# A change to a kernel

A Trainium2 kernel in raw Bass. Each change is traced through the code before it is run; then its result is given, and at the end why.

## The inputs

From the reference program:

~~~python
kernel_name = 'mk_gnn_resnorm_d4_gnn_r32_6cab62'
~~~

The reference program's inputs, by name, type and shape:

~~~text
x: float32 [3125, 16]
src: int32 [103125]
dst: int32 [103125]
edge_attr_16: float32 [103125, 16]
edge_type_8: int32 [103125]
edge_type_90: int32 [103125]
edge_weight: float32 [103125]
L0_gnn_weight: float32 [16]
L0_gnn_self_loop_weight: float32 []
L1_gnn_W_l: float32 [16, 16]
L1_gnn_b_l: float32 [16]
L1_gnn_W_r: float32 [16, 16]
L2_gnn_edge_emb: float32 [8, 256]
L2_gnn_w_ih: float32 [48, 16]
L2_gnn_w_hh: float32 [48, 16]
L2_gnn_b_ih: float32 [48]
L2_gnn_b_hh: float32 [48]
L3_gnn_Ws: float32 [16, 16]
L3_gnn_Wa: float32 [1, 48]
L3_gnn_weight: float32 [30, 16, 16]
L3_gnn_w_comp: float32 [90, 30]
~~~

## The kernel

This version passes the check below. Parts that the changes do not touch are left out, as marked.

~~~python
import concourse.bass as bass
from concourse import mybir
from contextlib import ExitStack
NODES, EDGES, D = 3125, 103125, 16
P = 128
HI = -(-NODES // P)
GROUPS = 5
BLOCKS = HI // GROUPS
SPAN = BLOCKS * P
PADDED = HI * P
TILES = -(-EDGES // P)
WHOLE = EDGES // P
LAST = EDGES - WHOLE * P
T = 13
BATCHES = TILES // T
TURNS = BATCHES // 2
TYPES, RELS, BASES = 8, 90, 30
PARTS = 3
ROW3 = D + 1
CUT = 30
STACK = P // D
STACKS = -(-TILES // STACK)
FULL_STACKS = WHOLE // STACK
PIECES = [(0, 14), (14, 42), (42, 66), (66, STACKS)]
PIECE_BANK = [4, 5, 4, 4]
EARLY = PIECES[0][1]
LATE = PIECES[1][1]
STAGES = 8
ROW_GROUPS, GROUP_ROWS = 4, 32
QUADS = -(-HI // ROW_GROUPS)
EPS = 1e-5
WEIGHTS = 13
ROUND = float(3 << 22)
GD = GROUPS * D
DUOS = (T + 1) // 2
W = 8
SLOTS = T * W
PAIR = HI * W
BAND = P + W
STEP2 = -(-NODES * 2 * P * T // EDGES)
STEP1 = STEP2 // 2
MARGIN = (P - STEP1) // 2
SPREAD = MARGIN + PADDED + 1
PICKING = (0, 2, 3)
BY_DMA = {0: (4, 4), 2: (4, 5), 3: (6, 6)}
PICKS = {n: [T - k for k in by_slot] for n, by_slot in BY_DMA.items()}
PICKED = max(max(n) for n in PICKS.values())
TYPED = max(PICKS[3])
KEPT = max(PICKS[2])
PICK_BANKS = {0: 2, 2: 2, 3: 2}
PICK_BUFFERS = {0: 2, 2: 2, 3: 1}
PICK_STEP = {0: 86, 2: 86, 3: 86}
# ... lines 53 to 59 stand in the diff
FAR_COLS = [PARTS * D, PARTS * D + 1, PARTS * D, PARTS * 2 * D]
FAR_STRIDE = [256, 256, 256, 512]
FAR_BANKS = [3, 3, 3, 5]
GANGS = [(0, 5), (5, 9), (9, 13)]
class Steps:
    def __init__(self, sem):
        self.sem, self.base, self.at, self.turn = sem, 0, 0, None
    def mark(self, ins):
        ins.then_inc(self.sem, 1)
        self.at += 1
    def value(self):
        return self.base + self.at + (0 if self.turn is None else self.turn)
class Room:
    def __init__(self, region, size):
        self.region, self.size, self.at = region, size, 0
    def cut(self, n, dt=None, wide=1):
        lo, self.at = self.at, self.at + n * wide
        assert self.at <= self.size, (self.at, self.size)
        piece = self.region[:, lo:self.at]
        return piece if dt is None else piece.bitcast(dt)
def gnn_kernel(nc, a, tables, out):
    fp32, bf16, fp16, i32 = mybir.dt.float32, mybir.dt.bfloat16, mybir.dt.float16, mybir.dt.int32
    ALU, ACT, AX = mybir.AluOpType, mybir.ActivationFunctionType, mybir.AxisListType
    assert BATCHES * T == TILES and LATE - EARLY == TURNS - 3 and TURNS * 2 == BATCHES and BLOCKS * GROUPS == HI
    with ExitStack() as ctx:
        def sb(name, shape, dt=fp32):
            return ctx.enter_context(nc.sbuf_tensor(name, shape, dt))
        def sem(name):
            return ctx.enter_context(nc.semaphore(name))
# ... lines 89 to 95 left out
        codes1 = src_codes[:, 0:BATCHES * 2 * DUOS].bitcast(fp16).rearrange("p (b k t) -> p b k t", k=2, t=2 * DUOS)
# ... lines 97 to 99 left out
        slot_code = sb("slot_code", [SLOTS, BATCHES])
# ... lines 101 to 110 left out
        win = sb("win", [SLOTS, 2, P])
        slots = sb("slots", [SLOTS, 2, PARTS * D + 1])
# ... lines 113 to 120 left out
        band_room.at = 0
# ... lines 122 to 126 left out
        slots_wide_room.at = 0
# ... lines 128 to 153 left out
        spread = sb("spread", [P, SPREAD])
        offset, src_a, src_code, src_hi = (spread[:, k * TILES:(k + 1) * TILES] for k in range(4))
# ... lines 156 to 168 left out
        agg = sb("agg", [P, HI, D])
# ... lines 170 to 180 left out
        slot_first = sb("slot_first", [SLOTS, BATCHES], i32)
        slot_start = sb("slot_start", [SLOTS, BATCHES], i32)
# ... lines 183 to 212 left out
        psum = ctx.enter_context(nc.psum_tensor("psum", [P, 8, 512], fp32))
        flat = psum[:].rearrange("p b c -> p (b c)")
# ... lines 215 to 274 left out
        slots_out = sems("slots_out")
# ... lines 276 to 278 left out
        turned_out = sems("turned_out", (2, 3))
        win_ready = sems("win_ready")
        window_ready = sems("window_ready")
        window_taken = sems("window_taken")
# ... lines 283 to 305 left out
        def far_part(layer, lo):
            c = FAR_COLS[layer]
            return far_sums(layer)[:, :, 0:GROUPS * c].rearrange("p j (a c) -> p j a c", a=GROUPS)[:, :, :, lo:lo + D]
# ... lines 309 to 311 left out
        def bank(name):
            return psum[:, 5 + fill_no[name] % 3, :]
        def picked_rows(layer, q):
            at, n, step = 512 * PICK_BANKS[layer] * (q % PICK_BUFFERS[layer]), PICKS[layer][q], PICK_STEP[layer]
            return flat[:, at:at + n * step].rearrange("p (t c) -> p t c", t=n)[:, :, 0:GD]
# ... lines 317 to 321 left out
        def slot_onehot(b):
            return onehot8[:, :, bass.ds(b * T, T)].rearrange("p w t -> p t w")
# ... lines 324 to 331 left out
        def quad(n):
            return psum[:, 4 * (n % 2):4 * (n % 2) + 4, 0:CUT * ROW3]
        block = ctx.enter_context(nc.Block())
        @block.sync
        def _(sp):
# ... lines 337 to 363 left out
            def send(b, q):
                n = PICKS[0][q] * P
                at = b * (T * P) + BY_DMA[0][q] * P
                sp.dma_start(code_all[:, q, 0:n], tables["codes"][bass.ds(at, n)].partition_broadcast(P)).then_inc(code_all_ready[0][q], 16)
            def send_types(b, q):
                n = TYPED * P
                at = b * (T * P) + (BY_DMA[3][q] + TILES) * P
                sp.dma_start(type_all[:, q, 0:n], tables["codes"][bass.ds(at, n)].partition_broadcast(P)).then_inc(code_all_ready[3][q], 16)
            def kept(b, lo, hi):
                return tables["lookups"][bass.ds(b * P, P), :].rearrange("p (j e) -> p j e", j=GROUPS)[:, :, lo * P:hi * P]
# ... lines 374 to 377 left out
            def load_half(b, q, h):
                n = PICKS[2][q]
                lo, hi = ((0, HALF), (HALF, n))[h]
                sp.dma_start(lookup[:, q, :, lo * P:hi * P], kept(b, KEPT - n + lo, KEPT - n + hi)).then_inc(half_loaded[h][q], 16)
# ... lines 382 to 386 left out
            def load_stack(i):
                sp.dma_start(attr[:, bass.ds(i + EARLY, 1), :], a["attr_stacks"][:, bass.ds(i + EARLY, 1), :]).then_inc(loaded["attr"], 16)
# ... lines 389 to 393 left out
            def send_all():
# ... lines 395 to 405 left out
                for q in range(2):
                    keep_lookup(BATCHES - 2 + q, q)
# ... lines 408 to 472 left out
        def _(pool):
# ... lines 474 to 476 left out
            nc.gpsimd.iota(slot_start[:], pattern=[[STEP2, TURNS], [STEP1, 2]], base=-MARGIN,
# ... lines 478 to 485 left out
            def gather(layer):
                width = ROW3 if layer == 3 else D
                with pool.Fori(0, TURNS) as i:
                    for q in range(2):
# ... lines 490 to 494 left out
                        for t in range(BY_DMA[layer][q]):
                            nc.gpsimd.indirect_dma_start(
                                rows[:, q, t, 0:width], None, table_of(layer),
                                bass.IndirectOffsetOnAxis(row_ring[:, q, t:t + 1], 0)).then_inc(gathered[layer][q], 16)
            def far_gather(layer):
                width = ROW3 if layer == 3 else D
                with pool.Fori(0, TILES) as i:
                    pool.wait_ge(far_index_ready, i + (layer * TILES + 1))
                    pool.sem_inc(pool_turn, 1)
                    nc.gpsimd.indirect_dma_start(
                        far_row[:, 0:width], None, table_of(layer),
                        bass.IndirectOffsetOnAxis(far_index[:, 0:1], 0)).then_inc(far_gathered[layer], 16)
# ... lines 507 to 521 left out
        def _(act):
# ... lines 523 to 531 left out
            def clear_spread():
                nc.scalar.copy(spread[:], zeros[:, 0:1].to_broadcast([P, SPREAD])).then_inc(spread_cleared, 1)
            def picking(layer):
                numbers = rows3 if layer == 3 else rows0
                by_dma = BY_DMA[layer]
                act.sem_inc(slots_out[layer], 1)
                if layer >= 2:
                    act.sem_inc(turned_out[layer], 1)
                if layer == 3:
                    act.sem_inc(rows_copied, 2)
                def fill(b, q):
                    nc.scalar.copy(row_ring[:, q, 0:by_dma[q]], numbers[:, bass.ds(b * T, by_dma[q])]).then_inc(ring_ready[layer], 1)
                def take_slots(b, q):
                    act.wait_ge(scattered[layer], b + 3)
                    act.wait_ge(window_ready[layer], b + 1)
                    if layer == 0:
                        nc.scalar.copy(slots[:, q, 0:PARTS * D], psum[0:SLOTS, SLOT_BANK[0], 0:PARTS * D]).then_inc(slots_out[layer], 1)
                    if layer == 2:
                        at = 512 * SLOT_BANK[2]
                        nc.scalar.copy(slots_typed[0:PARTS * D, :].rearrange("c (y t w) -> c t y w", y=TYPES, w=W),
                                       flat[0:PARTS * D, at:at + T * TYPES * W].rearrange("c (t y w) -> c t y w", t=T, w=W)).then_inc(slots_out[layer], 1)
                    if layer == 3:
                        nc.scalar.copy(slots_scored[:].rearrange("d (k t w) -> d t k w", k=2, w=W),
                                       psum[0:D, SLOT_BANK[3], 0:T * 2 * W].rearrange("d (t k w) -> d t k w", t=T, w=W)).then_inc(slots_out[layer], 1)
                def take_mixed(b):
                    act.wait_ge(slots_mixed_ready, b + 1)
                    nc.scalar.copy(slots_mixed[:], psum[:, TURN_BANK, 0:SLOTS]).then_inc(mixed_out, 1)
                def take_turned(b, q):
# ... lines 560 to 562 left out
                    act.wait_ge(window_ready[layer], b + 1)
                    nc.scalar.copy(slots[:, q, 0:OUT_COLS[layer]],
                                   psum[0:SLOTS, TURN_BANK, TURN_AT[layer]:TURN_AT[layer] + OUT_COLS[layer]]).then_inc(turned_out[layer], 1)
                def body(b, q, turn, following, before):
                    par = parts[:, q, :].rearrange("p (t k d) -> p t k d", t=T, k=PARTS)
                    act.wait_ge(gathered[layer][q], turn * (16 * by_dma[q]) + 16 * by_dma[q])
# ... lines 569 to 588 left out
                    if layer >= 2 and before >= 2:
                        take_turned(b - 2, q)
                    if before >= 1:
# ... lines 592 to 605 left out
                for q in range(2):
                    body(BATCHES - 2 + q, q, TURNS - 1, False, 2)
                if layer >= 2:
                    take_turned(BATCHES - 2, 0)
                take_slots(BATCHES - 1, 1)
                if layer >= 2:
                    take_turned(BATCHES - 1, 1)
            def counting():
                act.sem_inc(slots_out[1], 1)
                act.sem_inc(gang_out, 2)
                def take_gang(b, q, k):
                    lo, hi = GANGS[k]
                    act.wait_ge(gang_filled, b * 3 + (k + 7))
                    act.wait_ge(scattered[1], b + 1)
                    nc.scalar.copy(tall[:, q, 0:HI * SLOTS].rearrange("p (h t w) -> p t h w", h=HI, w=W)[:, lo:hi],
                                   gang_sums((q + k) % 2, hi - lo).rearrange("p t (h w) -> p t h w", w=W)).then_inc(gang_out, 1)
                def take_slots(b, q):
                    act.wait_ge(scattered[1], b + 3)
                    act.wait_ge(window_ready[1], b + 1)
                    nc.scalar.copy(slots[:, q, 0:OUT_COLS[1]], psum[0:SLOTS, SLOT_BANK[1], 0:OUT_COLS[1]]).then_inc(slots_out[1], 1)
                def body(b, q, before):
                    take_gang(b, q, 0)
                    if before:
# ... lines 629 to 636 left out
                take_slots(BATCHES - 1, 1)
# ... lines 638 to 681 left out
            def take_scores(k):
                lo, hi = PIECES[k][0] * STACK, min(PIECES[k][1] * STACK, TILES)
                act.wait_ge(attr_filled, k + 1)
                nc.scalar.copy(attr_score[:, lo:hi], psum[:, PIECE_BANK[k], 0:hi - lo]).then_inc(attr_scored, 1)
# ... lines 686 to 725 left out
        def _(dve):
# ... lines 727 to 803 left out
            link(V.tensor_tensor(x_part[2], by_group(square[:]), x_part[1], ALU.subtract))
            def slots_of_edges(lo, hi, link):
                for k in range(W):
                    last = V.tensor_scalar(onehot8[:, k, lo:hi], offset[:, lo:hi], float(k), None, ALU.is_equal)
                link(last)
                dve.sem_inc(slots_known, 1)
            def codes_of_edges(link):
                whole_of(src_hi, P, link)
                by_batch = [t.rearrange("p (b t) -> p b t", t=T) for t in (src_hi, rows0[:], offset)]
                V.memset(codes1[:, :, :, T:2 * DUOS], 0.0)
                V.scalar_tensor_tensor(codes1[:, :, 0, 0:T], by_batch[0], -float(P), by_batch[1], ALU.mult, ALU.add)
                V.scalar_tensor_tensor(codes1[:, :, 1, 0:T], by_batch[0], float(W), by_batch[2], ALU.mult, ALU.add)
                V.scalar_tensor_tensor(typed_slot[:], edge_i["type8"], float(W), offset, ALU.mult, ALU.add)
            def last_of_setup(link):
                V.scalar_tensor_tensor(rows3[:], rows0[:], float(RELS), edge_i["type90"], ALU.mult, ALU.add)
                dve.wait_ge(loaded["weights"], 16 * WEIGHTS)
                V.tensor_tensor(gate_b[:, 0:2 * D], b_ih[:, 0:2 * D], b_hh[:, 0:2 * D], ALU.add)
                V.tensor_copy(gate_b[:, 2 * D:3 * D], b_ih[:, 2 * D:3 * D])
                link(V.tensor_copy(gate_b[:, 3 * D:4 * D], b_hh[:, 2 * D:3 * D]))
                dve.sem_inc(edges_done, 1)
            near, away = Steps(near_step), Steps(far_step)
            def near_link(ins):
                near.mark(ins)
                dve.wait_ge(near.sem, near.value())
            def tiles_of(b, lo=0, hi=T):
                return bass.ds(b * T + lo, hi - lo)
            def make_window(layer, b, q):
                dve.wait_ge(window_ready[layer], b + 1)
                V.tensor_scalar(win[:, q, :], count[0:SLOTS, 0:P], slot_code[:, bass.ds(b, 1)], None,
# ... lines 833 to 841 stand in the diff
                    shape = [P, DUOS, hi - lo, 2]
                    code = codes1[:, bass.ds(b, 1), k, :].rearrange("p b (u t) -> p (b u) t", t=2)
                    last = V.tensor_tensor(edge_onehot[:, q, :, lo:hi, :],
                                           count_twice[:, 0:hi - lo, :].unsqueeze(1).to_broadcast(shape),
# ... lines 846 to 852 stand in the diff
                    for q in range(2):
                        dve.wait_ge(lookup_saved[q], 16 * TURNS)
                    dve.wait_ge(iota_done, 3)
                    make_onehots(0, 0)
                dve.wait_ge(sums_ready, layer + 1)
                def by_bank(t):
# ... lines 859 to 866 stand in the diff
                if layer == 1:
                    near_link(V.tensor_copy(inv_count[:].rearrange("p (b h) -> p b h", b=5), back[:, :, :, c - 1]))
                if layer == 3:
                    near_link(V.tensor_copy(by_bank(agg2[:]), back[:, :, :, D:2 * D]))
                dve.sem_inc(sums_taken, 1)
            def picking(layer):
                by_dma = BY_DMA[layer]
                lookups = {0: range(BLOCKS), 2: (), 3: (BLOCKS,)}[layer]
                if layer:
                    near_link(V.tensor_copy(x_part[0], by_group(x)))
                    near_link(V.tensor_tensor(by_group(square[:]), by_group(x), x_part[0], ALU.subtract))
                    near_link(V.tensor_copy(x_part[1], by_group(square[:])))
                    near_link(V.tensor_tensor(x_part[2], by_group(square[:]), x_part[1], ALU.subtract))
                dve.sem_inc(picked_taken[layer], PICK_BUFFERS[layer])
                dve.sem_inc(rows_taken[layer], 2)
                dve.sem_inc(window_taken[layer], 1)
                if layer == 3:
                    dve.sem_inc(matrices_taken, 1)
                def look_up(q, turn, k):
                    if k == lookups[0]:
                        dve.wait_ge(code_all_ready[layer][q], turn * 16 + 16)
                    if k == 0 and not (isinstance(turn, int) and turn == 0):
                        dve.wait_ge(lookup_saved[q], turn * 16)
                    n = PICKS[layer][q]
                    if k < BLOCKS:
                        last = V.tensor_scalar(lookup[:, q, k, 0:n * P], code_all[:, q, 0:n * P],
                                               block_code[:, k:k + 1], None, ALU.is_equal)
                    else:
                        last = V.tensor_scalar(type_lookup[0:RELS, q, 0:n * P], type_all[0:RELS, q, 0:n * P],
# ... lines 896 to 898 left out
                def body(b, q, turn, following, before):
                    n, first = PICKS[layer][q], by_dma[q]
                    par = parts[:, q, :].rearrange("p (t k d) -> p t k d", t=T, k=PARTS)
                    some = iter(lookups)
                    def between():
                        k = next(some, None)
                        if following and k is not None:
                            look_up(q, turn + 1, k)
                    dve.wait_ge(picked[layer], b + 1)
                    mask = masked[:, 0:n * GD]
                    V.tensor_tensor(mask.rearrange("p (t d a) -> p t d a", t=n, a=GROUPS),
                                    picked_rows(layer, q).rearrange("p t (d a) -> p t d a", a=GROUPS),
                                    in_group[:, tiles_of(b, first), :].unsqueeze(2).to_broadcast([P, n, D, GROUPS]),
                                    ALU.mult).then_inc(picked_taken[layer], 1)
                    if layer < 3:
                        between()
                    dve.wait_ge(picked_taken[layer], b + (1 + PICK_BUFFERS[layer]))
                    row = rows[:, q, first:T, 0:D] if layer < 3 else source_x[:, 0:n, :]
                    V.tensor_reduce(row, mask.rearrange("p (t d a) -> p t d a", t=n, a=GROUPS), AX.X,
                                    ALU.add).then_inc(reduced[layer], 1)
                    if layer < 3:
                        between()
                    landed = turn * (16 * first) + 16 * first
                    if layer == 0:
                        dve.wait_ge(gathered[layer][q], landed)
                        dve.wait_ge(reduced[layer], b + 1)
                        V.tensor_tensor(msg[:, q, :, :], rows[:, q, :, 0:D],
                                        edge_w[:, tiles_of(b)].unsqueeze(2).to_broadcast([P, T, D]),
                                        ALU.mult).then_inc(rows_taken[layer], 1)
                        between()
                        if before >= 2:
                            make_window(layer, b - 2, q)
# ... lines 931 to 938 stand in the diff
                        shape = [P, T, TYPES * W]
                        V.tensor_tensor(typed_onehot[:, q, :, :], count[:, 0:TYPES * W].unsqueeze(1).to_broadcast(shape),
                                        typed_slot[:, tiles_of(b)].unsqueeze(2).to_broadcast(shape), ALU.is_equal)
                        between()
                        dve.wait_ge(gathered[layer][q], landed)
                        dve.wait_ge(reduced[layer], b + 1)
                        dve.wait_ge(part1_ready[layer], b + 1)
                        V.tensor_tensor(rest[:], rows[:, q, :, 0:D], par[:, :, 0, :], ALU.subtract).then_inc(rows_taken[layer], 1)
                        between()
                        if before >= 2:
                            make_window(layer, b - 2, q)
# ... lines 950 to 959 stand in the diff
                            last_of_setup(near_link)
                        return
                    prod, mats = product[:, 0:n * D * D], matrices[:, 0:n * D * D]
                    source, source_t = source_x[:, 0:n, :], source_tmp[:, 0:n, :]
                    dve.wait_ge(reduced[layer], b + 1)
                    V.tensor_tensor(source_t, source, score_wide[:, 0, :].unsqueeze(1).to_broadcast([P, n, D]),
                                    ALU.mult).then_inc(tmp_ready, 1)
                    if before >= 3:
                        add_window(layer, b - 3, 1 - q, turn - 2 + q)
                    if before >= 2:
                        make_window(layer, b - 2, q)
                    dve.wait_ge(tmp_ready, b + 1)
                    V.tensor_reduce(rows[:, q, first:T, D], source_t, AX.X, ALU.add).then_inc(multiplied, 1)
                    dve.wait_ge(matrices_ready, b + 1)
                    V.tensor_tensor(prod.rearrange("p (t o i) -> p t o i", t=n, o=D),
                                    mats.rearrange("p (t o i) -> p t o i", t=n, o=D),
                                    source.unsqueeze(2).to_broadcast([P, n, D, D]), ALU.mult).then_inc(matrices_taken, 1)
                    between()
                    dve.wait_ge(matrices_taken, b + 2)
                    dve.wait_ge(scattered[layer], b + 1)
                    V.tensor_reduce(msg[:, q, first:T, :], prod.rearrange("p (t o i) -> p t o i", t=n, o=D), AX.X, ALU.add)
                    dve.wait_ge(gathered[layer][q], landed)
                    dve.wait_ge(multiplied, b + 1)
                    V.tensor_tensor(score[:], rows[:, q, :, D], attr_score[:, tiles_of(b)], ALU.add).then_inc(rows_taken[layer], 1)
                    dve.wait_ge(rows_taken[layer], b + 3)
                    V.tensor_tensor(scored8[:, q, :, W:2 * W], slot_onehot(b),
                                    score[:].unsqueeze(2).to_broadcast([P, T, W]), ALU.mult).then_inc(moving_ready[layer], 1)
                if layer == 0:
                    for k in range(GROUPS - 1):
                        V.tensor_scalar(in_group[:, :, k], src_a, float(k), None, ALU.is_equal)
                    near_link(V.tensor_scalar(in_group[:, :, GROUPS - 1], src_a, float(GROUPS - 1), None, ALU.is_equal))
                for q in range(2):
                    for k in lookups:
                        look_up(q, 0, k)
                if layer == 0:
                    slots_of_edges(0, 2 * T, near_link)
                if layer == 3:
                    dve.wait_ge(attr_scored, 4)
                for b in range(4):
                    if b == 3:
                        dve.wait_ge(spread_cleared, layer + 1)
                    body(b, b % 2, b // 2, True, b)
                with dve.Fori(0, TURNS - 3) as i:
                    for q in range(2):
                        body(i * 2 + (4 + q), q, i + 2, True, 4)
# ... lines 1005 to 1011 stand in the diff
                for q in range(2):
                    dve.wait_ge(window_taken[layer], BATCHES - 1 + q)
                    add_window(layer, BATCHES - 2 + q, q, TURNS - 1)
                collect(layer)
            def counting():
                part = [xparts1[:, :, k * D:(k + 1) * D] for k in range(PARTS)]
                V.memset(xparts1[:, :, PARTS * D:PARTS * D + 1], 1.0)
                V.memset(tall[:, :, HI * SLOTS:HI * SLOTS + P - SLOTS], 0.0)
                near_link(V.tensor_copy(part[0], x))
                near_link(V.tensor_tensor(square[:], x, part[0], ALU.subtract))
                near_link(V.tensor_copy(part[1], square[:]))
                near_link(V.tensor_tensor(part[2], square[:], part[1], ALU.subtract))
                dve.wait_ge(spread_cleared, 2)
                dve.sem_inc(window_taken[1], 1)
                def body(b, q, turn, before):
                    if before:
                        dve.wait_ge(gang_filled, b * 3 + 3)
                        make_onehots(b, q)
                    if before >= 1:
                        make_window(1, b - 1, 1 - q)
                    if before >= 2:
                        add_window(1, b - 2, q, turn - 1)
                for b in range(2):
                    body(b, b, 0, b)
                with dve.Fori(0, TURNS - 1) as i:
                    for q in range(2):
                        body(i * 2 + (2 + q), q, i + 1, 2)
                make_window(1, BATCHES - 1, 1)
                for q in range(2):
                    dve.wait_ge(window_taken[1], BATCHES - 1 + q)
                    add_window(1, BATCHES - 2 + q, q, TURNS - 1)
                collect(1)
            marks_of = [12, 12, 14, 14]
            def far_layer(layer):
# ... lines 1046 to 1057 left out
                away.base, away.at = away.base + away.at, 0
                probe = marks_of[layer]
                with dve.Fori(0, TILES) as i:
                    away.turn = i * probe
                    now, here = i + (layer * TILES + 1), bass.ds(i, 1)
# ... lines 1063 to 1077 left out
                    if layer == 2:
# ... lines 1079 to 1081 left out
                        V.tensor_copy(far_typeT[0:TYPES, :], psum[0:TYPES, 7, 0:P]).then_inc(far_type_ready, 1)
                        dve.wait_ge(far_matrix, i + 1)
                        link(V.tensor_tensor(far_product.rearrange("p (m h) -> p m h", m=D),
                                             psum[:, 6, 0:D * D].rearrange("p (m h) -> p m h", m=D),
# ... lines 1086 to 1101 left out
                    assert away.at == probe, (layer, away.at)
                away.base, away.at, away.turn = away.base + TILES * probe, 0, None
                dve.wait_ge(sums_ready, layer + 1)
                for dst, lo in ((agg, 0), (agg2, D))[:2 if layer == 3 else 1]:
                    link(V.tensor_copy(by_group(dst[:]), far_part(layer, lo)))
                    for k in range(1, PARTS):
                        link(V.tensor_tensor(by_group(dst[:]), by_group(dst[:]), far_part(layer, lo + k * d), ALU.add))
# ... lines 1109 to 1138 left out
            link(V.tensor_tensor(agg[:], agg[:], wide(l0_w[:]), ALU.mult))
            link(V.scalar_tensor_tensor(agg[:], x, l0_self[:], agg[:], ALU.mult, ALU.add))
            link(V.tensor_tensor(agg[:], agg[:], x, ALU.add))
            link(V.tensor_scalar(agg[:], agg[:], 0.0, 1.0, ALU.max, ALU.min))
            link(V.tensor_tensor(y[:], agg[:], x, ALU.add))
# ... lines 1144 to 1147 left out
            link(V.tensor_tensor(cat[:, :, D:2 * D], agg[:], each(inv_count[:]), ALU.mult))
            dve.sem_inc(cat_ready, 1)
            link(V.tensor_tensor(agg[:], x, wide(l1_b[:]), ALU.add))
# ... lines 1151 to 1160 left out
            sums = psum[:, 0:ROW_GROUPS, 0:QUADS * D].rearrange("p k (g d) -> p g k d", d=D)
            V.tensor_tensor(y[:, 0:whole, :].rearrange("p (g k) d -> p g k d", k=ROW_GROUPS), sums[:, 0:QUADS - 1],
                            agg[:, 0:whole, :].rearrange("p (g k) d -> p g k d", k=ROW_GROUPS), ALU.add)
            link(V.tensor_tensor(y[:, whole:HI, :], sums[:, QUADS - 1, 0:HI - whole, :], agg[:, whole:HI, :], ALU.add))
            norm(1, 3)
            scatter(2)
            link(V.tensor_copy(cat[:, :, D:2 * D], agg[:]))
# ... lines 1168 to 1171 left out
            for k in range(ROW_GROUPS):
                n = len(range(k, HI, ROW_GROUPS))
                link(V.tensor_tensor(gates[:, k:HI:ROW_GROUPS, :], psum[:, k, 0:n * 4 * D].rearrange("p (h c) -> p h c", h=n),
# ... lines 1175 to 1178 left out
            link(V.tensor_tensor(agg[:], gates[:, :, 0:D], gates[:, :, 3 * D:4 * D], ALU.mult))
            V.tensor_tensor(gates[:, :, 2 * D:3 * D], gates[:, :, 2 * D:3 * D], agg[:], ALU.add).then_inc(gate_in, 1)
            dve.wait_ge(gate_out, 2)
            new = gates[:, :, 2 * D:3 * D]
            link(V.tensor_tensor(agg[:], x, new, ALU.subtract))
            link(V.tensor_tensor(agg[:], agg[:], gates[:, :, D:2 * D], ALU.mult))
            link(V.tensor_tensor(agg[:], agg[:], new, ALU.add))
            link(V.tensor_tensor(y[:], agg[:], x, ALU.add))
# ... lines 1187 to 1200 left out
            link(V.tensor_tensor(agg[:], agg[:], each(mean[:]), ALU.mult))
            link(V.tensor_tensor(agg[:], agg[:], agg2[:], ALU.add))
            link(V.tensor_tensor(y[:], agg[:], x, ALU.add))
            norm(3, 6)
        @block.tensor
        def _(pe):
# ... lines 1207 to 1219 left out
            def linear(weights, c):
                for g in range(QUADS):
                    for k, h in enumerate(four(g)):
                        rows_of = slice(GROUP_ROWS * k, GROUP_ROWS * (k + 1))
                        last = nc.tensor.matmul(psum[:, k, g * c:(g + 1) * c], catT[rows_of, g * P:(g + 1) * P], weights[rows_of, :],
                                                start=True, stop=True)
                last.then_inc(linear_filled, 1)
            def far_layer(layer):
                c = FAR_COLS[layer]
                if layer == 2:
                    pe.wait_ge(cat_ready, 3)
                for b in range(FAR_BANKS[layer]):
                    nc.tensor.matmul(psum[:, b, :], zeros[:, 0:P], zeros[:], start=True, stop=False)
                with pe.Fori(0, TILES) as i:
                    if layer == 2:
                        pe.wait_ge(far_typed, i + 1)
                        nc.tensor.transpose(psum[0:TYPES, 7, 0:P], far_type, ident[:]).then_inc(far_turned, 1)
                        pe.wait_ge(far_type_ready, i + 1)
                        nc.tensor.matmul(psum[:, 6, 0:D * D], far_typeT[0:TYPES, :], emb_rows[:], start=True, stop=True).then_inc(far_matrix, 1)
                    pe.wait_ge(far_moving_ready, i + (layer * TILES + 1))
                    for j in range(BLOCKS):
                        last = nc.tensor.matmul(far_sums(layer)[:, j, 0:GROUPS * c], far_onehot[:, j * P:(j + 1) * P],
                                                far_moving[:, 0:GROUPS * c], start=False, stop=False, skip_group_check=True)
                    last.then_inc(far_added, 1)
                for b in range(FAR_BANKS[layer]):
                    last = nc.tensor.matmul(psum[:, b, :], zeros[:, 0:P], zeros[:], start=False, stop=True)
                last.then_inc(sums_ready, 1)
            def add_slots(layer, b, q):
                c = OUT_COLS[layer]
                if layer >= 2:
                    pe.wait_ge(turned_out[layer], b + 2)
                else:
                    pe.wait_ge(slots_out[layer], b + 2)
                pe.wait_ge(win_ready[layer], b + 1)
# ... lines 1254 to 1268 stand in the diff
                    last = nc.tensor.transpose(turned(c)[:, h // 5, h % 5, :], piece, ident[0:c, 0:c])
                last.then_inc(sums_ready, 1)
            def picking(layer):
                pe.sem_inc(scattered[layer], 2)
                pe.sem_inc(window_ready[layer], 2)
                def pick(b, q, turn, lo=0, hi=T):
                    one_hots = late_lookup if layer == 3 else lookup
                    n = PICKS[layer][q]
                    if lo == 0:
                        if layer == 0:
                            pe.wait_ge(lookup_ready[layer], b + 1)
                        if layer == 3:
                            pe.wait_ge(late_lookup_loaded[q], turn * 16 + 16)
                        pe.wait_ge(picked_taken[layer], b + 1)
                    for t in range(lo, min(hi, n)):
                        if layer == 2 and t in (0, HALF):
                            pe.wait_ge(half_loaded[t // HALF][q], turn * 16 + 16)
                        for j in range(BLOCKS):
                            for k in range(PARTS):
                                last = nc.tensor.matmul(picked_rows(layer, q)[:, t, :], one_hots[:, q, j, t * P:(t + 1) * P], xparts[:, j, k, :],
                                                        start=j == 0 and k == 0, stop=j == BLOCKS - 1 and k == PARTS - 1)
                        if layer == 2 and t == HALF - 1:
                            last.then_inc(half_picked, 1)
                    if hi >= n:
                        last.then_inc(picked[layer], 1)
                def pick_matrices(b, q):
                    pe.wait_ge(lookup_ready[layer], b + 1)
                    pe.wait_ge(matrices_taken, b + 1)
# ... lines 1297 to 1301 left out
                def scatter(b, q):
                    pe.wait_ge(moving_ready[layer], b + 1)
                    pe.wait_ge(slots_out[layer], b + 1)
                    if layer != 2:
                        pe.wait_ge(onehot_ready[layer], b + 1)
                    if layer == 3:
                        pe.wait_ge(turned_out[layer], b + 1)
                    for t in range(T):
                        par = parts[:, q, t * PARTS * D:(t + 1) * PARTS * D]
                        if layer == 0:
                            last = nc.tensor.matmul(psum[:, SLOT_BANK[0], 0:PARTS * D], band_of(q, t), par, start=t == 0, stop=t == T - 1)
                        if layer == 2:
                            at = 512 * SLOT_BANK[2] + t * TYPES * W
                            last = nc.tensor.matmul(flat[0:PARTS * D, at:at + TYPES * W], par, typed_onehot[:, q, t, :], start=True, stop=True)
                        if layer == 3:
                            last = nc.tensor.matmul(psum[0:D, SLOT_BANK[3], t * 2 * W:(t + 1) * 2 * W], msg[:, q, t, :], scored8[:, q, t, :],
                                                    start=True, stop=True)
                    last.then_inc(scattered[layer], 1)
                def mix_types(b):
                    pe.wait_ge(slots_out[2], b + 2)
                    pe.wait_ge(turned_out[2], b + 1)
                    pe.sem_inc(pe_turn, 1)
                    typed = slots_typed[0:PARTS * D, :].rearrange("c (y s) -> c y s", y=TYPES)
                    for k in range(TYPES):
                        at = GROUP_COLS * (k % COL_GROUPS)
                        last = nc.tensor.matmul(psum[at:at + GROUP_COLS, TURN_BANK, 0:SLOTS], emb[:, k, :], typed[:, k],
                                                start=k < COL_GROUPS, stop=k >= TYPES - COL_GROUPS)
                    last.then_inc(slots_mixed_ready, 1)
                def turn_slots(b, q):
                    pe.wait_ge(slots_out[layer], b + 2)
                    pe.wait_ge(turned_out[layer], b + 1)
                    if layer == 3:
                        pe.sem_inc(pe_turn, 1)
                    if layer == 2:
                        pe.wait_ge(mixed_out, b + 1)
                        last = nc.tensor.matmul(psum[0:SLOTS, TURN_BANK, TURN_AT[2]:TURN_AT[2] + D], slots_mixed[:], fold[:], start=True, stop=True)
                    if layer == 3:
                        scored = slots_scored[:].rearrange("d (k s) -> d k s", k=2)
                        for k in range(2):
                            at = TURN_AT[3] + k * D
                            last = nc.tensor.transpose(psum[0:SLOTS, TURN_BANK, at:at + D], scored[:, k], ident[0:D, 0:D])
                    last.then_inc(slots_turned[layer], 1)
                def body(b, q, turn, following, before):
                    if layer == 3 and following >= 1:
                        pick_matrices(b + 1, 1 - q)
                    if layer == 3 and before:
                        turn_slots(b - 1, 1 - q)
                    if layer == 2:
                        if following >= 2:
                            pick(b + 2, q, turn + 1, 0, HALF)
                        if before:
                            mix_types(b - 1)
                        if following >= 2:
                            pick(b + 2, q, turn + 1, HALF)
                    elif following >= 2:
                        pick(b + 2, q, turn + 1)
                    if layer >= 2:
                        if layer == 2 and before:
# ... lines 1360 to 1372 stand in the diff
                if layer == 3:
                    pick_matrices(0, 0)
                pick(1, 1, 0)
                if layer == 0:
                    score_first()
                body(0, 0, 0, 2, False)
                body(1, 1, 0, 2, True)
                with pe.Fori(0, TURNS - 2) as i:
                    for q in range(2):
                        body(i * 2 + (2 + q), q, i + 1, 2, True)
                body(BATCHES - 2, 0, TURNS - 1, 1, True)
                body(BATCHES - 1, 1, TURNS - 1, 0, True)
                if layer == 2:
# ... lines 1386 to 1393 stand in the diff
            def counting():
                pe.sem_inc(scattered[1], 2)
                pe.sem_inc(window_ready[1], 2)
                pe.sem_inc(gang_filled, 6)
                def count_gang(b, q, k):
                    lo, hi = GANGS[k]
                    if k == 0:
                        pe.wait_ge(gang_ready, b + 1)
                    pe.wait_ge(gang_out, b * 3 + (k + 1))
                    for t in range(lo, hi):
                        last = nc.tensor.matmul(gang_sums((q + k) % 2, hi - lo)[:, t - lo, :], edge_onehot[:, q, t // 2, 0:P, t % 2],
                                                edge_onehot[:, q, t // 2, P:P + PAIR, t % 2], start=True, stop=True)
                    last.then_inc(gang_filled, 1)
                def sum_slots(b, q):
                    pe.wait_ge(gang_out, b * 3 + 5)
                    pe.wait_ge(slots_out[1], b + 1)
                    for h in range(HI):
                        last = nc.tensor.matmul(psum[:, SLOT_BANK[1], 0:OUT_COLS[1]], tall[:, q, h * SLOTS:h * SLOTS + P], xparts1[:, h, :],
                                                start=h == 0, stop=h == HI - 1)
                    last.then_inc(scattered[1], 1)
                pe.wait_ge(attr_scored, 2)
                def body(b, q, before):
                    count_gang(b, q, 0)
                    if before:
                        sum_slots(b - 1, 1 - q)
                    count_gang(b, q, 1)
                    count_gang(b, q, 2)
                    if before:
                        add_slots(1, b - 1, 1 - q)
# ... lines 1423 to 1427 left out
                sum_slots(BATCHES - 1, 1)
                add_slots(1, BATCHES - 1, 1)
# ... lines 1430 to 1442 left out
            def score_piece(k):
                for g in range(*PIECES[k]):
                    n, at = min(STACK, TILES - g * STACK), STACK * (g - PIECES[k][0])
                    last = nc.tensor.matmul(psum[:, PIECE_BANK[k], at:at + n], attr[0:n * D, g, :], attr_w[0:n * D, 0:n], start=True, stop=True)
# ... lines 1447 to 1516 left out
def kernel(**inputs):
# ... lines 1518 to 1542 left out
    give("first_by_slot", _np.repeat(_np.transpose(_np.reshape(first, (BATCHES, T))), W, axis=0))
# ... lines 1544 to 1556 left out
    tables = {
        "wrel": nc.dram_tensor("wrel_flat", (RELS * D * D,), f32).ap(),
        "codes": nc.dram_tensor("edge_codes", (2 * TILES * P,), _mybir.dt.float16).ap(),
        "lookups": nc.dram_tensor("pick_one_hots", (BATCHES * P, GROUPS * KEPT * P), _mybir.dt.bfloat16).ap(),
# ... lines 1561 to 1568 left out
~~~

## The check

Each version is built for the chip and then run in the instruction-level simulator with its race detector on. The run must end, and the outputs must be finite and agree with the reference within bounds. A version can fail by a data race, a semaphore race, a deadlock, NaN or inf, wrong values, a read of memory that it has not written, or a refusal by the build. The simulator fills memory that was never written with NaN and refuses most reads of bytes that still belong to an earlier tile.

## Change 1, to the kernel above

~~~diff
--- before.py
+++ after.py
@@ -53,7 +53,7 @@
 SLOT_BANK = {0: 6, 1: 6, 2: 4, 3: 6}
 TURN_BANK, WINDOW_BANK = 6, 7
 TURN_AT = {2: 128, 3: 256}
-SIDE = 32
+SIDE = {0: 64, 2: 32}
 COL_GROUPS, GROUP_COLS = 4, 32
 HALF = 5
 OUT_COLS = [PARTS * D, PARTS * D + 1, D, 2 * D]
@@ -833,9 +833,10 @@
                                 ALU.is_equal).then_inc(win_ready[layer], 1)
             def add_window(layer, b, q, turn):
                 dve.wait_ge(window_ready[layer], b + 3)
-                at, lo = bass.ds(turn * STEP2 + q * STEP1, P), SIDE * q if layer == 2 else 0
-                hi = lo + OUT_COLS[layer]
-                V.tensor_tensor(spread[lo:hi, at], spread[lo:hi, at], psum[lo:hi, WINDOW_BANK, 0:P],
+                if layer in SIDE and q == 1:
+                    dve.wait_ge(window_taken[layer], b + 1)
+                at, lo, c = bass.ds(turn * STEP2 + q * STEP1, P), q * SIDE.get(layer, 0), OUT_COLS[layer]
+                V.tensor_tensor(spread[0:c, at], spread[0:c, at], psum[lo:lo + c, WINDOW_BANK, 0:P],
                                 ALU.add).then_inc(window_taken[layer], 1)
             def make_onehots(b, q):
                 for k, (lo, hi) in enumerate(((0, P), (P, P + PAIR))):
@@ -846,7 +847,7 @@
                                            code.unsqueeze(2).to_broadcast(shape), ALU.is_equal)
                 last.then_inc(gang_ready, 1)
             def collect(layer):
-                c = OUT_COLS[layer] if layer != 2 else SIDE + D
+                c = OUT_COLS[layer]
                 dve.wait_ge(window_taken[layer], BATCHES + 1)
                 dve.sem_inc(spread_ready, 1)
                 if layer == 0:
@@ -859,8 +860,6 @@
                     return t.rearrange("p (b h) d -> p b h d", b=5)
                 back = turned(c)
                 near_link(V.tensor_copy(by_bank(agg[:]), back[:, :, :, 0:D]))
-                if layer == 2:
-                    near_link(V.tensor_tensor(by_bank(agg[:]), by_bank(agg[:]), back[:, :, :, SIDE:SIDE + D], ALU.add))
                 if layer < 2:
                     for k in range(1, PARTS):
                         near_link(V.tensor_tensor(by_bank(agg[:]), by_bank(agg[:]), back[:, :, :, k * D:(k + 1) * D], ALU.add))
@@ -931,8 +930,8 @@
                         dve.wait_ge(part1_ready[layer], b + 1)
                         V.tensor_tensor(rest[:], msg[:, q, :, :], par[:, :, 0, :], ALU.subtract).then_inc(rest_ready[layer], 1)
                         between()
-                        if before >= 3:
-                            add_window(layer, b - 3, 1 - q, turn - 2 + q)
+                        if before >= 4 and q == 0:
+                            add_window(layer, b - 4, 0, turn - 2)
                         between()
                     if layer == 2:
                         dve.wait_ge(scattered[layer], b + 1)
@@ -950,10 +949,11 @@
                         between()
                         if before >= 4 and q == 0:
                             add_window(layer, b - 4, 0, turn - 2)
-                            add_window(layer, b - 3, 1, turn - 2)
                     if layer < 3:
                         dve.wait_ge(part2_ready[layer], b + 1)
                         V.tensor_tensor(par[:, :, 2, :], rest[:], par[:, :, 1, :], ALU.subtract).then_inc(moving_ready[layer], 1)
+                        if before >= 4 and q == 0:
+                            add_window(layer, b - 3, 1, turn - 2)
                         if layer == 0 and before == 1:
                             slots_of_edges(2 * T, TILES, near_link)
                             codes_of_edges(near_link)
@@ -1005,7 +1005,7 @@
                 for q in range(2):
                     body(BATCHES - 2 + q, q, TURNS - 1, False, 4)
                 make_window(layer, BATCHES - 2, 0)
-                if layer == 2:
+                if layer in SIDE:
                     add_window(layer, BATCHES - 4, 0, TURNS - 2)
                 add_window(layer, BATCHES - 3, 1, TURNS - 2)
                 make_window(layer, BATCHES - 1, 1)
@@ -1254,15 +1254,19 @@
                 pe.wait_ge(window_taken[layer], b + 1)
                 nc.tensor.matmul(psum[0:c, WINDOW_BANK, 0:P], slots[:, q, 0:c], win[:, q, :],
                                  start=True, stop=True).then_inc(window_ready[layer], 1)
-            def add_two(b):
-                pe.wait_ge(turned_out[2], b + 3)
-                pe.wait_ge(win_ready[2], b + 2)
-                pe.wait_ge(window_taken[2], b + 1)
+            def add_two(layer, b):
+                if layer == 0:
+                    pe.wait_ge(slots_out[0], b + 3)
+                else:
+                    pe.wait_ge(turned_out[2], b + 3)
+                pe.wait_ge(win_ready[layer], b + 2)
+                pe.wait_ge(window_taken[layer], b + 1)
                 for q in range(2):
-                    nc.tensor.matmul(psum[SIDE * q:SIDE * q + D, WINDOW_BANK, 0:P], slots[:, q, 0:D], win[:, q, :],
-                                     start=True, stop=True).then_inc(window_ready[2], 1)
+                    lo, c = SIDE[layer] * q, OUT_COLS[layer]
+                    nc.tensor.matmul(psum[lo:lo + c, WINDOW_BANK, 0:P], slots[:, q, 0:c], win[:, q, :],
+                                     start=True, stop=True).then_inc(window_ready[layer], 1)
             def collect(layer):
-                c = OUT_COLS[layer] if layer != 2 else SIDE + D
+                c = OUT_COLS[layer]
                 pe.wait_ge(spread_ready, layer + 1)
                 for h in range(HI):
                     piece = spread[0:c, MARGIN + h * P:MARGIN + (h + 1) * P]
@@ -1360,13 +1364,13 @@
                             turn_slots(b - 1, 1 - q)
                         scatter(b, q)
                         if layer == 2 and before and q == 0:
-                            add_two(b - 2)
+                            add_two(2, b - 2)
                         if layer == 3 and before:
                             add_slots(layer, b - 1, 1 - q)
                     else:
-                        if before:
-                            add_slots(layer, b - 1, 1 - q)
                         scatter(b, q)
+                        if before and q == 0:
+                            add_two(0, b - 2)
                 pick(0, 0, 0)
                 if layer == 2:
                     pe.wait_ge(attr_scored, 3)
@@ -1386,8 +1390,8 @@
                     mix_types(BATCHES - 1)
                 if layer >= 2:
                     turn_slots(BATCHES - 1, 1)
-                if layer == 2:
-                    add_two(BATCHES - 2)
+                if layer in SIDE:
+                    add_two(layer, BATCHES - 2)
                 else:
                     add_slots(layer, BATCHES - 1, 1)
                 collect(layer)
~~~

### Trace

1. The diff, hunk by hunk.
 - `SIDE` becomes `{0: 64, 2: 32}`.
 - DVE `add_window`: a new `window_taken >= b + 1` wait for odd batches of layers 0 and 2. Both halves now go to `spread[0:c]`, read from `psum[lo:lo+c]` of bank 7.
 - DVE `collect`: `c` is 16 for layer 2, and the second-half add is dropped.
 - Layer 0 body: `add_window(b-4)` at even b only. The b-3 add for layers 0 and 2 now sits after `moving_ready`.
 - DVE tail: `add_window(BATCHES-4)` for layer 0 too.
 - PE: `add_two(layer, b)`; layer 0 matmuls write partitions 0:48 and 64:112.
 - PE `collect`: `c`.
 - PE layer 0 body: `scatter`, then `add_two(0, b-2)` at even b, with `add_two` in the tail.

2. Constants: TILES = 806, BATCHES = 62, TURNS = 31, SLOTS = 104, D = 16. `OUT_COLS` is 48, 49, 16, 32.

3. Counter values in layer 0. `window_ready` starts at 2 and is m+3 after window matmul m. `window_taken` starts at 1 and is m+2 after add m. `slots_out` starts at 1 and is m+2 after `take_slots(m)`. `win_ready` is m+1 after `make_window(m)`, with no visible preset.

4. First trips on PE. Body 0 and body 1 issue no window matmul. Body 2 does `pick(4)`, `scatter(2)`, `add_two(0,0)`. That last call needs `slots_out >= 3` (take_slots(1)), `win_ready >= 2` (make_window(1)) and `window_taken >= 1` (preset). `take_slots(1)` needs `window_ready >= 2`, the preset. `make_window(1)` is in DVE body 3 and needs `window_ready >= 2`, also the preset.

5. Can DVE body 3 reach `make_window(1)` while PE sits in body 2? It needs `picked >= 4`, and `pick(3)` is issued in PE body 1. It needs rows gathered for batch 3, whose ring fill precedes ACT body 3, because that body begins by waiting on the same gather. ACT body 2 holds the take of slots 1, whose `window_ready` wait is met by the preset and whose `scattered` wait needs scatter(1) of PE body 1. The `part1_ready` wait comes after `make_window`. No cycle through these lines.

6. DVE also waits `spread_cleared >= layer+1` before body 3. Could `clear_spread` stand behind `take_slots(2)`, which needs `window_ready >= 3`? The call site is left out. Layer 2 already had PE `add_two(0)` waiting for `make_window(1)` of body 3 behind the same `spread_cleared` wait, and the same `take_slots` wait on `window_ready`. In that layer the clear must already precede the take. Whether layer 0 shares the call site is unprinted, so nothing is concluded from it.

7. Middle trip, even b, say 10. DVE body 10 runs `make_window(8)`, needing `window_ready >= 9`, that is matmul 6. Matmuls 6 and 7 are `add_two(6)` in PE body 8, which needs `win_ready >= 8` (make_window(7), DVE body 9), `slots_out >= 9` (take_slots(7), ACT body 8 by the b-1 pattern) and `window_taken >= 7` (add 5, DVE body 8). Add 5 needs `window_ready >= 8`, from PE body 6. DVE body 9 needs `pick(9)` from PE body 7, already issued. `make_window(7)` needs `window_ready >= 8`, matmul 5. Every edge points backward. Then `add_window(6)` needs 9 and `add_window(7)` needs 10, both from PE body 8.

8. ACT in between: `take_slots(8)` needs `window_ready >= 9`, matmul 6, so `slots[:,0]` is no longer read. `take_slots(9)` needs 10, matmul 7. `scatter(9)` needs `slots_out >= 10`, from take 8, which follows PE body 8. PE has passed that point, so the longer lag holds.

9. Last trips. The loop's final i = 27 has b = 58, adding 54 and 55. Body 60 adds 56 and 57 with turn-2 = 28, the right pair. PE body 60 runs `add_two(58)` with `win_ready >= 60` from DVE body 61. Tail: `make_window(60)` needs 61, add 58 needs 61, add 59 needs 62 and `window_taken >= 60`, `make_window(61)` needs 62. PE `add_two(60)` needs `slots_out >= 63`, `win_ready >= 62`, `window_taken >= 61`, all met. Adds 60 and 61 give 63, which is the `BATCHES + 1` in `collect`. Each batch is added once.

10. Is there a read-after-write on overlapping `spread` columns? The Trainium skill's page on VectorE says its drain does not make same-engine read-after-write safe. Odd add b waits `window_taken >= b+1`, so add b-1 has completed. Even add b waits `window_ready >= b+3`; matmul b followed PE's `window_taken >= b+1`, so add b-1 completed there also. This matters newly for layer 2, whose halves formerly used different rows, and the added line covers it.

11. Bank 7: the DVE may read partitions 0:48 for even b while PE writes 64:112 for b+1. These are quadrants 0-1 and 2-3. The Trainium skill's PSUM page states that different quadrants of one bank may be accessed at once, and that `first_mm` clears only written quadrants. With 48 columns a spacing of 32 would overlap; 64 does not. The next pair's first matmul waits for both adds. A read of the upper half waits for both matmuls.

12. Operand legality. The matmul output is 48 partitions starting at 64, one of the allowed column starts, ending at 112; lhsT is `slots[0:104, q, 0:48]` and N is 128. The DVE op has one SBUF input and output at partition 0 and one PSUM input at 64. The compiler's start-partition comparison on the VectorE page is on SBUF inputs, and only one is present. It is also one PSUM input, within the limit.

13. Window pair buffers: `win[:, q]` is rewritten after matmul b-2 by `make_window`'s wait. `band_of` and `parts` keep the `scattered` waits; moving scatter ahead only makes it earlier.

14. Layer 2: adding rows 0:16 for both halves gives the whole sum, so dropping the `SIDE:SIDE + D` add is consistent. Both `collect` functions use c = 16, so PE and DVE form the same `turned(16)` view. Its definition is left out, but it takes c already as 48, 49 and 32. One fewer `near_link` is absorbed by the `Steps` count at build. The moved b-3 add still finds `window_ready >= b`, from PE body b-2.

15. Layers 1 and 3: `SIDE.get(layer, 0)` gives lo = 0, the rows `add_slots` writes; no new wait, and `layer in SIDE` is false. Layer 3 returns to its own `add_window` calls, since the moved one is under `layer < 3`. The first layer 0 add, now in body 4, is still after `spread_cleared`.

16. Weighing: no fault is found in the printed lines. The riskiest new access is the odd `add_window` reading `spread` rows just written, closed by `dve.wait_ge(window_taken[layer], b + 1)`. Next is the upper bank 7 half, closed by the 64-partition spacing. The remaining doubt is the unprinted ACT call order in layer 0. The forecast is a pass.

Verdict before the run: it passes the check (chance of passing: 86 in 100).

### Result

The version passed the check.

## Why change 1 passed

A near version failed with a data race:

~~~text
RaceCondition: Single-core race (core 0)
READ(spread) without proper synchronization with prior op WRITE(spread) which is DVE instruction #141, but this READ is only synchronized with DVE instructions through #136.
Prior Instruction I-1565 : DVE TensorTensor out=[dt.float32@spread_set:R[DVE_tmp_1570][[3240, 48], [1, 128]]] in=[dt.float32@spread_set:R[DVE_tmp_1570][[3240, 48], [1, 128]], dt.float32@psum_set+3584:[[4096, 48], [1, 128]]] op=AluOpType.add  update:S[window_taken0]++1
[cut]
~~~

From that version to this one:

~~~diff
--- before.py
+++ after.py
@@ -834,4 +834,6 @@
             def add_window(layer, b, q, turn):
                 dve.wait_ge(window_ready[layer], b + 3)
+                if layer in SIDE and q == 1:
+                    dve.wait_ge(window_taken[layer], b + 1)
                 at, lo, c = bass.ds(turn * STEP2 + q * STEP1, P), q * SIDE.get(layer, 0), OUT_COLS[layer]
                 V.tensor_tensor(spread[0:c, at], spread[0:c, at], psum[lo:lo + c, WINDOW_BANK, 0:P],
@@ -931,5 +933,4 @@
                         if before >= 4 and q == 0:
                             add_window(layer, b - 4, 0, turn - 2)
-                            add_window(layer, b - 3, 1, turn - 2)
                         between()
                     if layer == 2:
@@ -949,8 +950,9 @@
                         if before >= 4 and q == 0:
                             add_window(layer, b - 4, 0, turn - 2)
-                            add_window(layer, b - 3, 1, turn - 2)
                     if layer < 3:
                         dve.wait_ge(part2_ready[layer], b + 1)
                         V.tensor_tensor(par[:, :, 2, :], rest[:], par[:, :, 1, :], ALU.subtract).then_inc(moving_ready[layer], 1)
+                        if before >= 4 and q == 0:
+                            add_window(layer, b - 3, 1, turn - 2)
                         if layer == 0 and before == 1:
                             slots_of_edges(2 * T, TILES, near_link)
~~~

The riskiest place is the odd `add_window` in layers 0 and 2. Both halves of a pair now read and rewrite `spread[0:c, at]` in 128-column windows only `STEP1` apart, so the odd add reads columns that the even add has just written.

In layer 0 the old one-by-one order came from the tensor queue: each window matmul in `add_slots` waited for `window_taken[layer] >= b + 1`. Layer 2 was already paired, but its two halves used different rows of `spread`. `add_two` waits once per pair, so `window_ready[layer] >= b + 3` for an odd b does not imply that add b-1 has finished. The new `dve.wait_ge(window_taken[layer], b + 1)` does: the preset is 1 and add m leaves m+2, so b+1 means add b-1 is complete. Even adds are covered by the wait in `add_two`.

The near version lacks that wait and issues the two adds back to back. Its message names a prior write of 48 rows from `psum_set+3584` (7 × 512, bank 7) at partition 0, updating `window_taken0`: an even layer 0 add, instruction #141. The read is ordered only through #136. The reader is cut off, and is likely the odd add that follows.

The rule comes from the message. The Trainium skill's VectorE page agrees that the drain does not make a same-engine read-after-write safe. Moving the odd add behind `moving_ready` alone supplies no completion wait. No chip was run.

The trace in hindsight. The forecast was right. Step 10 decided it: it asked about overlapping `spread` columns and closed odd adds with the new wait and even adds through the tensor engine's wait. The near version's message confirms that risk for layer 0; it does not show layer 2, which the step stressed. Recounting the presets, batches 0, 10 and 54 to 61, and the final 63 gives the trace's values.

Steps 5, 6 and 14 leaned on left-out lines: the ACT body, the place of `clear_spread`, and `turned`. The pass settles the doubt over ACT order for the simulator only; layer 0 completes without deadlock there. The chip's behaviour is not run.

To carry over. When window matmuls are paired under one wait and both results are added into overlapping SBUF columns, recount which add each wait proves complete. The second add of a pair needs a wait that proves the first add complete, or an explicit drain between them, even on the same Vector queue.
